# A change to a kernel

A Trainium2 kernel in raw Bass. Each change is traced through the code before it is run; then its result is given, and at the end why.

## The inputs

The reference program's inputs, by name, type and shape:

~~~text
x: float32 [16, 56, 128]
ctx_1024: float32 [16, 1500, 128]
L0_xattn_Wq: float32 [128, 128]
L0_xattn_bq: float32 [128]
L0_xattn_Wk: float32 [128, 128]
L0_xattn_bk: float32 [128]
L0_xattn_Wv: float32 [128, 128]
L0_xattn_bv: float32 [128]
L0_xattn_Wo: float32 [128, 128]
L0_ffn_w_gate: float32 [384, 128]
L0_ffn_w_up: float32 [384, 128]
L0_ffn_w_down: float32 [128, 384]
L1_xattn_Wq: float32 [128, 128]
L1_xattn_Wk: float32 [128, 128]
L1_xattn_Wv: float32 [128, 128]
L1_xattn_gru_wih: float32 [384, 128]
L1_xattn_gru_whh: float32 [384, 128]
L1_xattn_gru_bih: float32 [384]
L1_xattn_gru_bhh: float32 [384]
L1_xattn_slot_norm_w: float32 [128]
L1_xattn_input_norm_w: float32 [128]
L1_ffn_Wg: float32 [8, 128, 512]
L1_ffn_Wu: float32 [8, 128, 512]
L1_ffn_Wd: float32 [8, 512, 128]
~~~

## The kernel

This version passes the check below. Parts that the changes do not touch are left out, as marked.

~~~python
from contextlib import ExitStack
import numpy as np
import concourse.bass as bass
from concourse import mybir
F32 = mybir.dt.float32
F16 = mybir.dt.float16
I32 = mybir.dt.int32
ALU = mybir.AluOpType
ACT = mybir.ActivationFunctionType
AX = mybir.AxisListType
D = 128
BATCH = 16
TOK = 56
T = BATCH * TOK
HALF = T // 2
CTX = 1500
CH = 125
NCH = CTX // CH
HEADS, HD = 16, 8
GROUPS = 4
GH = HEADS // GROUPS
GR = GH * HD
GW = GH * TOK
COLS = HEADS * TOK
MAXT = COLS // 128
KCOLS = 500
NK = CTX // KCOLS
# ... lines 28 to 30 left out
W_SCALE = 8.0
SHIFT_SCALE = 64.0
# ... lines 33 to 50 left out
def wait(engine, semaphore, value):
    if isinstance(value, int) and value <= 0:
        return
    engine.wait_ge(semaphore, value)
# ... lines 55 to 58 left out
def build(nc, dram, out):
    with ExitStack() as ctx:
        def sbuf(name, shape, dt=F32, stack=ctx):
            return stack.enter_context(nc.sbuf_tensor(name, shape, dt))
        def sem(name):
            return ctx.enter_context(nc.semaphore(name))
        ps = ctx.enter_context(nc.psum_tensor("ps", [128, 8, 512], F32))
        MAXB, OUTB, MISC = 4, 6, 7
# ... lines 67 to 70 left out
        ctx_hi = sbuf("ctx_hi", [128, BATCH, CTX], F16)
        ctx_lo = sbuf("ctx_lo", [128, BATCH, CTX], F16)
# ... lines 73 to 76 left out
        sd = sbuf("sd", [128, GW])
        rstd = sbuf("rstd", [128, GW])
        row_sq = sbuf("row_sq", [CH, BATCH, NCH])
        w0T = sbuf("w0T", [128, 9, 128])
        ident32 = sbuf("ident32", [128, 128])
# ... lines 82 to 90 stand in the diff
        wv_hi = sbuf("wv_hi", [128, 128], F16, stack=sa)
        wv_lo = sbuf("wv_lo", [128, 128], F16, stack=sa)
        bq_rep = sbuf("bq_rep", [3 * GR, GROUPS], stack=sa)
        bias_qkv = sbuf("bias_qkv", [128, 3], stack=sa)
        bk_scaled = sbuf("bk_scaled", [128, 1], stack=sa)
        head_mask = sbuf("head_mask", [128, HEADS], stack=sa)
        slot_mask = sbuf("slot_mask", [3 * GR, GH], stack=sa)
# ... lines 98 to 104 stand in the diff
        qdiag = [sbuf(f"qdiag{p}", [128, COLS], F16, stack=sa) for p in range(2)]
        q_rep = sbuf("q_rep", [3 * GR, GROUPS, T], F16, stack=sa)
        q_hi = sbuf("q_hi", [128, T], F16, stack=sa)
        v_aug = [sbuf(f"v_aug{p}", [128, NCH, GROUPS, VAUG], stack=sa) for p in range(2)]
        probs = [sbuf(f"probs{p}", [128, COLS], stack=sa) for p in range(3)]
        out_raw = sbuf("out_raw", [128, BATCH, GW], stack=sa)
        tile_max = sbuf("tile_max", [128, MAXT, NK], stack=sa)
        early = out_raw[:].rearrange("p b w -> p (b w)")
        normed = early[:, 0:T]
# ... lines 114 to 125 stand in the diff
        rms_inv = sbuf("rms_inv", [CH, BATCH, NCH])
        row_scale = sbuf("row_scale", [CH, BATCH, NCH])
# ... lines 128 to 151 left out
        query_hi = sbuf("query_hi", [128, T], F16, stack=sc)
        query_lo = sbuf("query_lo", [128, T], F16, stack=sc)
# ... lines 154 to 162 left out
        first_square = sbuf("first_square", [128, GW], stack=sc)
# ... lines 164 to 178 left out
        silu, hidden = ([ffn32[:, 2 * W1 + HALF * (RING * k + i):][:, 0:HALF] for i in range(RING)] for k in range(2))
        w1_hi, w1_lo = ([ffn16[:, W1 * (3 * k + i):][:, 0:W1] for i in range(3)] for k in range(2))
        hidden_hi, hidden_lo = ([ffn16[:, 6 * W1 + HALF * (RING * k + i):][:, 0:HALF] for i in range(RING)] for k in range(2))
        x_hi, x_lo = (ffn16[:, 6 * W1 + HALF * 2 * RING + T * k:][:, 0:T] for k in range(2))
# ... lines 183 to 189 left out
        magic_ready, constants = sem("magic_ready"), sem("constants")
        ready = sem("ready")
        wk_split = sem("wk_split")
        ln_mean, ln_centred, ln_squared, ln_var, ln_sd, ln_rstd, ln_spread, ln_out = (
            sem("ln_" + n) for n in ("mean", "centred", "squared", "var", "sd", "rstd", "spread", "out"))
        q_ready, q_hi_done, q_lo_done = sem("q_ready"), sem("q_hi_done"), sem("q_lo_done")
        q_built, qdiag_built = sem("q_built"), sem("qdiag_built")
        k_ready, k_hi_done, k_lo_done = sem("k_ready"), sem("k_hi_done"), sem("k_lo_done")
        stack_loaded = [sem(f"stack_loaded{p}") for p in range(2)]
        v_ready, v_done = sem("v_ready"), sem("v_done")
        max_ready, max_done = sem("max_ready"), sem("max_done")
        neg_done, pair_hi_done, pair_done = sem("neg_done"), sem("pair_hi_done"), sem("pair_done")
# ... lines 202 to 220 left out
        c_scores, c_maxed, c_biased, c_exped, c_summed, c_inverted, c_weighted, c_attended = (
            sem("c_" + n) for n in ("scores", "maxed", "biased", "exped", "summed", "inverted", "weighted", "attended"))
# ... lines 223 to 232 left out
        h_ready, silu_done, hidden_done, h_hi_done, h_lo_done, h_used, x4_done = (
# ... lines 234 to 243 stand in the diff
        TENSOR_AT = dict(sums=15, turn=18, gates=19, means=24, spread=30, project=30)
        SCALAR_AT = dict(copy=15, tanh=16, cand=18, hi=26)
        VECTOR_AT = dict(rows=14, hidden=19, slots=20, root=24, normed=27, lo=28)
# ... lines 247 to 249 left out
        def schedule(half, it, slots, unit, stages, unit_last=False):
            for slot in slots:
                if unit is not None and not unit_last:
                    unit(slot)
                for offset, for_queries, work in stages:
# ... lines 255 to 260 left out
                    if pair < 0:
                        pair += PAIRS
                        if isinstance(it, int) and it == 0:
# ... lines 264 to 266 left out
                    if of_half < 0 or (for_queries and isinstance(of_it, int) and of_it == ITERS - 1):
                        continue
                    work((of_half * ITERS + of_it) * PAIRS + pair, (of_half * (ITERS - 1) + of_it) * PAIRS + pair, of_half, pair)
                if unit is not None and unit_last:
                    unit(slot)
        def iterations(engine, unit_of, stages, before_drain=None, unit_last=False):
# ... lines 273 to 278 left out
            if before_drain is not None:
# ... lines 280 to 283 left out
        PICKS = (MAXB, 2)
        PROJ = (MISC, MAXB)
        NORMS = [(xT[:], probs[0][:], probs[1][:], normed)] + 3 * [(xT[:], centred_b, squared_b, stream[:])]
        shift_psum = [ps[:, MAXB + p, :].bitcast(F16) for p in range(2)]
        def landed(b, p, dmas):
# ... lines 289 to 297 stand in the diff
            return t[:].unsqueeze(2).to_broadcast([128, 3 * FFN0 // WBLOCK, WBLOCK])
        def by_batches(engine, first, last, body):
            with engine.Fori(0, (last - first) // 2) as turn:
                b = turn * 2 + first
                body(b, first % 2)
# ... lines 303 to 310 stand in the diff
        later_list = [(slot_w[:], "slot_w"), (wv1[:], "wv1"), (wihT[:], "wihT"), (whhT[:], "whhT"), (norm_w[:], "norm_w"), (gru_b[:], "gru_b")]
        LATER = 16 * len(later_list)
        @block.sync
        def _(sp):
# ... lines 315 to 320 left out
            def stack(b, p):
                wait(sp, k_hi_done, NK * (b + 1))
                wait(sp, k_lo_done, NK * (b + 1))
# ... lines 324 to 330 stand in the diff
            load(0, 0)
            for dst, name in k_list:
                sp.dma_start(dst, dram[name]).then_inc(k_params, 16)
            for dst, name in param_list:
# ... lines 335 to 337 left out
            def turn(b, p):
                load(b + 2, p)
                stack(b, p)
                if isinstance(b, int) and b == 0:
# ... lines 342 to 345 left out
            by_batches(sp, 2, 14, turn)
# ... lines 347 to 371 left out
        def _(pool):
            def split(b, p):
                if not (isinstance(b, int) and b < 2):
                    pool.wait_ge(ctx_loaded[p], landed(b, p, 1))
                    nc.gpsimd.tensor_copy(ctx_hi[:, b, :], ctx32[:]).then_inc(ctx_split_hi, 1)
                pool.wait_ge(ctx_split_hi, b + 1)
                nc.gpsimd.tensor_tensor(ctx_lo[:, b, :], ctx32[:], ctx_hi[:, b, :], ALU.subtract).then_inc(ctx_split, 1)
            def plain_queries(b, p):
                wait(pool, max_ready, UNITS * (b - 1))
                nc.gpsimd.tensor_tensor(
                    qdiag[p][:].rearrange("p (h t) -> p h t", h=HEADS),
                    q_hi[:, bass.ts(b, TOK)].unsqueeze(1).to_broadcast([128, HEADS, TOK]),
                    head_mask[:].unsqueeze(2).to_broadcast([128, HEADS, TOK]), ALU.mult).then_inc(qdiag_built, 1)
            def stacked_queries(b, p):
                wait(pool, scores_ready, NCH * (b - 1))
                rows = 3 * GR
                for g in range(GROUPS):
                    last = nc.gpsimd.tensor_tensor(
                        qstack[p][0:rows, GW * g:GW * (g + 1)].rearrange("p (s t) -> p s t", s=GH),
# ... lines 391 to 426 left out
            by_batches(pool, 2, 14, turn)
# ... lines 428 to 432 left out
            nc.gpsimd.tensor_scalar(last_sig, last_sig, MAGIC_16, None, ALU.subtract).then_inc(pool_step, 1)
# ... lines 434 to 440 left out
            def unit_of(half, it):
                def unit(slot):
# ... lines 443 to 446 left out
                    if isinstance(it, int) and it == 0:
# ... lines 448 to 466 left out
            for u in range(UNITS_F):
# ... lines 468 to 470 left out
                nc.gpsimd.tensor_tensor(hidden_lo[i], hidden[i], hidden_hi[i], ALU.subtract).then_inc(h_lo_done, 1)
        @block.scalar
        def _(act):
# ... lines 474 to 477 left out
            def layernorm_sd(n):
                _, centred, squared, _ = NORMS[n]
                for h in range(2):
                    act.wait_ge(ln_centred, 2 * n + h + 1)
                    nc.scalar.activation(squared[:, bass.ts(h, HALF)], centred[:, bass.ts(h, HALF)], ACT.Square).then_inc(ln_squared, 1)
                act.wait_ge(ln_var, n + 1)
                wait(act, ln_rstd, n)
                nc.scalar.activation(sd[:], ps[:, 2, 0:GW], ACT.Sqrt, bias=eps_ln[:]).then_inc(ln_sd, 1)
            def exp(b, c):
                act.wait_ge(scores_ready, NCH * b + c + 1)
                wait(act, pv_done, NCH * b + c - 2)
                nc.scalar.activation(probs[c % 3][0:CH, :].rearrange("p (k w) -> p k w", k=2),
                                     score_tile(c)[0:CH], ACT.Exp,
# ... lines 491 to 500 stand in the diff
                wait(act, pv_done, NCH * (b - 1))
                src = ps[0:CH, MISC, :].rearrange("p (n r) -> p n r", r=GR)
# ... lines 503 to 514 stand in the diff
                if b == 0:
                    act.wait_ge(ready, 2)
                    layernorm_sd(0)
                    act.wait_ge(constants, 1)
                    k_high(0, 0, 0)
                    k_high(0, 0, 1)
            act.wait_ge(params, PARAMS)
            for i in range(2):
                act.wait_ge(q_ready, i + 1)
                nc.scalar.activation(q_hi[:, bass.ts(i, HALF)], ps[:, i, 0:HALF], ACT.Identity,
                                     bias=bias_qkv[:, 0:1]).then_inc(q_hi_done, 1)
            for i in range(2 * GROUPS):
                act.wait_ge(q_ready, i + 3)
                g, h = i // 2, i % 2
                nc.scalar.activation(q_rep[:, g, bass.ts(h, HALF)], ps[0:3 * GR, (2 + i) % 4, 0:HALF], ACT.Identity,
# ... lines 530 to 550 stand in the diff
            act.wait_ge(merged_ready, 1)
            nc.scalar.activation(to_query[:], ps[:, 6, 0:128], ACT.Copy, scale=norm_w[:, 0:1])
            nc.scalar.activation(to_gates[:], ps[:, 6, 128:512], ACT.Copy, scale=norm_w[:, 1:2]).then_inc(weighted, 1)
            for i in range(2 * F0 * 2):
                act.wait_ge(f_ready, i + 1)
                dst = (gate, up)[i // (2 * F0)]
                nc.scalar.copy(dst[:, i % (2 * F0) // 2, bass.ts(i % 2, HALF)], ps[:, i % 6, 0:HALF]).then_inc(f_copied, 1)
# ... lines 558 to 561 left out
            def rounded_here(n, k, t, done):
                act.wait_ge(scale_done, k + 1)
                nc.scalar.activation(t, t, ACT.Identity, bias=magic[:, 0:1], scale=q_inv[:, k:k + 1]).then_inc(act_step, 1)
                act.wait_ge(act_step, 2 * n + 1)
                nc.scalar.activation(t, t, ACT.Identity, bias=magic[:, 1:2]).then_inc(act_step, 1)
# ... lines 567 to 578 left out
            for h in range(2):
                act.wait_ge(first_ready, h + 1)
                nc.scalar.activation(query_hi[:, bass.ts(h, HALF)], ps[:, 6 + h, 0:HALF], ACT.Copy, scale=norm_w[:, 1:2]).then_inc(first_hi, 1)
# ... lines 582 to 584 left out
            def unit_of(half, it):
                def unit(slot):
                    b, k = divmod(slot, SLOTS)
                    n = (half * ITERS + it) * UNITS_C + b
                    if k == 0:
                        act.wait_ge(c_biased, n + 1)
                        if not (isinstance(n, int) and n < 4):
# ... lines 592 to 623 left out
            def silu_of(u):
                act.wait_ge(h_ready, u + 1)
                wait(act, hidden_done, u - RING + 1)
                nc.scalar.activation(silu[u % RING], ps[:, 2 * (u % 2), 0:HALF], ACT.Silu, scale=1.0 / W1_SCALE).then_inc(silu_done, 1)
# ... lines 628 to 637 left out
        def _(dve):
            def layernorm(n, after_squares=None, after_roots=None):
                src, centred, _, dst = NORMS[n]
                for h in range(2):
                    at = bass.ts(h, HALF)
                    dve.wait_ge(ln_mean, 2 * n + h + 1)
                    nc.vector.tensor_tensor(centred[:, at], src[:, at], ps[:, h, 0:HALF], ALU.subtract).then_inc(ln_centred, 1)
                if after_squares:
                    after_squares()
                dve.wait_ge(ln_sd, n + 1)
                nc.vector.reciprocal(rstd[:], sd[:]).then_inc(ln_rstd, 1)
                if after_roots:
                    after_roots()
                for h in range(2):
# ... lines 652 to 661 stand in the diff
                    dve.wait_ge(max_ready, UNITS * b + u + 1)
                    if u == 0:
# ... lines 664 to 678 stand in the diff
                nc.vector.tensor_copy(qstack[p][3 * GR:STACK_ROWS, :], shift_psum[p][3 * GR:STACK_ROWS, 0:COLS]).then_inc(shift_done, 1)
# ... lines 680 to 692 stand in the diff
            nc.vector.memset(magic[:, 1:2], -MAGIC).then_inc(magic_ready, 1)
            nc.vector.memset(ps[:, OUTB, :], 0.0).then_inc(ready, 1)
# ... lines 695 to 697 left out
            def step(instruction, semaphore, value):
                instruction.then_inc(semaphore, 1)
# ... lines 700 to 713 stand in the diff
            step(nc.vector.tensor_scalar(w0_scale[:], w0_scale[:], 1.0 / 7.0, 1e-12, ALU.mult, ALU.max), w0_step, 2)
            nc.vector.reciprocal(w0_inv[:], w0_scale[:]).then_inc(w0_step, 1)
            for i in range(2 * GROUPS):
                g, h = i // 2, i % 2
                dve.wait_ge(q_hi_done, i + 3)
                rows = slice(2 * GR, 3 * GR)
# ... lines 720 to 739 stand in the diff
                dve.wait_ge(ctx_split, BATCH)
                dve.wait_ge(row_sq_done, BATCH)
                nc.vector.reciprocal(a, ps[:, PICKS[h] + 1, 0:HALF]).then_inc(rden_done, 1)
                dve.wait_ge(rden_done, h + 1)
                nc.vector.tensor_tensor(b, ps[:, PICKS[h], 0:HALF], a, ALU.mult).then_inc(attn_done, 1)
                dve.wait_ge(attn_done, h + 1)
                nc.vector.tensor_scalar(a, b, bias_qkv[:, 2:3], None, ALU.add).then_inc(attn_bias_done, 1)
            normalise(0)
            evacuate_output(15)
            for h in range(2):
# ... lines 750 to 752 left out
                nc.vector.tensor_tensor(xT[:, bass.ts(h, HALF)], xT[:, bass.ts(h, HALF)], ps[:, PROJ[h], 0:HALF], ALU.add).then_inc(x1_done, 1)
# ... lines 754 to 759 left out
            layernorm(1, row_norms)
# ... lines 761 to 765 left out
            def scale_of(k, parts):
                if parts > 1:
                    chain(nc.vector.reduce_max(amax[:, k:k + 1], amax_part[:, k, 0:parts], AX.X))
                nc.vector.tensor_scalar(amax_diag[:], ident32[:], (amax if parts > 1 else amax_part[:, :, 0])[:, k:k + 1], None, ALU.mult).then_inc(amax_diag_done, 1)
                dve.wait_ge(amax_spread, k + 1)
                chain(nc.vector.reduce_max(amax_all[:, k:k + 1], ps[:, 7, 0:128], AX.X))
# ... lines 772 to 774 left out
            def rounded(k, t, done, value):
                chain(nc.vector.tensor_scalar(t, t, q_inv[:, k:k + 1], MAGIC, ALU.mult, ALU.add))
                nc.vector.tensor_scalar(t, t, MAGIC, q_scale[:, k:k + 1], ALU.subtract, ALU.mult).then_inc(done, 1)
                dve.wait_ge(done, value)
            def part_max(k, i, t):
                chain(nc.vector.tensor_reduce(amax_part[:, k, i:i + 1], t, AX.X, ALU.max, apply_absolute_value=True))
            def copied_maxima(k, t):
                for i in range(2 * F0):
                    dve.wait_ge(f_copied, (k - 1) * 2 * F0 + i + 1)
                    part_max(k, i, t[:, i // 2, bass.ts(i % 2, HALF)])
# ... lines 785 to 795 left out
            for f in range(F0 - 1):
                dve.wait_ge(sig_done, f + 1)
                chain(nc.vector.tensor_scalar(sig[:, f, :], sig[:, f, :], MAGIC_16, MAGIC_16 + TOP_16, ALU.add, ALU.min))
                chain(nc.vector.scalar_tensor_tensor(out=gate[:, f, :], in0=sig[:, f, :], scalar=MAGIC_16, in1=gate[:, f, :], op0=ALU.subtract, op1=ALU.mult))
# ... lines 800 to 813 left out
            for h in range(2):
                dve.wait_ge(down_ready, h + 1)
                nc.vector.tensor_tensor(xT[:, bass.ts(h, HALF)], xT[:, bass.ts(h, HALF)], ps[:, h, 0:HALF], ALU.add).then_inc(x2_done, 1)
            dve.wait_ge(x2_done, 2)
            def first_mean_squares():
                dve.wait_ge(ln_rstd, 3)
                nc.vector.tensor_tensor(first_square[:], ps[:, 2, 0:GW], rstd[:], ALU.mult).then_inc(first_sq, 1)
                dve.wait_ge(first_sq, 1)
                nc.vector.tensor_tensor(first_square[:], first_square[:], rstd[:], ALU.mult).then_inc(first_sq, 1)
            layernorm(2, None, first_mean_squares)
# ... lines 824 to 830 left out
            nc.vector.tensor_tensor(halves_of(squared_b), halves_of(centred_b), ps[:, 4:6, 0:HALF], ALU.mult).then_inc(first_slots, 1)
            for h in range(2):
                dve.wait_ge(first_hi, h + 1)
                nc.vector.scalar_tensor_tensor(out=query_lo[:, bass.ts(h, HALF)], in0=ps[:, 6 + h, 0:HALF], scalar=norm_w[:, 1:2],
                                               in1=query_hi[:, bass.ts(h, HALF)], op0=ALU.mult, op1=ALU.subtract).then_inc(first_done, 1)
            dve.wait_ge(rms_inv_done, 2)
            def logits_shift(half, it, b):
# ... lines 838 to 842 left out
                nc.vector.tensor_reduce(c_max[i][:].rearrange("p (k c) -> p k c", k=2), wide, AX.X, ALU.max).then_inc(c_maxed, 1)
# ... lines 844 to 847 left out
            def weights(n, half, b):
# ... lines 849 to 851 left out
                nc.vector.reduce_sum(c_sum[i][:], c_prob[b % 4][:], AX.X).then_inc(c_summed, 1)
# ... lines 853 to 889 left out
            def new_slots(m, k, half, pair):
                slots = slots_of(half, pair)
                dve.wait_ge(cand_done, m + 1)
                step(nc.vector.tensor_tensor(t[:, 4, :], slots, t[:, 3, :], ALU.subtract), g_step, 4 * m + 3)
# ... lines 894 to 910 left out
            def query_low(m, k, half, pair):
                at = bass.ts(half * PAIRS + pair, PT)
                dve.wait_ge(qc_hi, k + 1)
                nc.vector.scalar_tensor_tensor(out=query_lo[:, at], in0=ps[:, QUERY, 256:256 + PT], scalar=norm_w[:, 1:2], in1=query_hi[:, at],
                                               op0=ALU.mult, op1=ALU.subtract).then_inc(qc_done, 1)
            iterations(dve, unit_of, [
                (VECTOR_AT["rows"], False, update_rows), (VECTOR_AT["hidden"], False, hidden_part), (VECTOR_AT["slots"], False, new_slots),
                (VECTOR_AT["slots"], True, slot_squares), (VECTOR_AT["root"], True, root_guess), (VECTOR_AT["normed"], True, normed_slots),
# ... lines 919 to 923 left out
            def weights_low(e):
                dve.wait_ge(w1_hi_done, e + 1)
                nc.vector.scalar_tensor_tensor(out=w1_lo[e % 3], in0=w1_f32[e % 2], scalar=W1_SCALE, in1=w1_hi[e % 3],
                                               op0=ALU.mult, op1=ALU.subtract).then_inc(w1_lo_done, 1)
# ... lines 928 to 930 left out
            layernorm(3, lambda: weights_high(0), lambda: weights_low(0))
# ... lines 932 to 934 left out
            nc.vector.tensor_tensor(x_lo, stream[:], x_hi, ALU.subtract).then_inc(x_lo_done, 1)
            for u in range(UNITS_F):
# ... lines 937 to 939 left out
                nc.vector.scalar_tensor_tensor(out=hidden[i], in0=silu[i], scalar=1.0 / W1_SCALE, in1=ps[:, 2 * (u % 2) + 1, 0:HALF],
# ... lines 941 to 946 left out
            for h in range(2):
                dve.wait_ge(h_used, UNITS_F)
                nc.vector.scalar_tensor_tensor(out=xT[:, bass.ts(h, HALF)], in0=ps[:, 4 + h, 0:HALF], scalar=1.0 / W1_SCALE,
                                               in1=xT[:, bass.ts(h, HALF)], op0=ALU.mult, op1=ALU.add).then_inc(x4_done, 1)
        @block.tensor
        def _(pe):
            def layernorm(n, after_variance=None):
                src, _, squared, _ = NORMS[n]
                for i in range(2):
                    nc.tensor.matmul(ps[:, i, 0:HALF], ones_mean[:], src[:, bass.ts(i, HALF)], start=True, stop=True).then_inc(ln_mean, 1)
                pe.wait_ge(ln_squared, 2 * (n + 1))
                for i in range(4):
                    last = nc.tensor.matmul(ps[32 * i:32 * i + 32, 2, 0:GW], ones_mean[:, 0:32], squared[:, bass.ts(i, GW)], start=True, stop=True)
                last.then_inc(ln_var, 1)
                if after_variance:
                    after_variance()
                pe.wait_ge(ln_rstd, n + 1)
                for i in range(4):
                    last = nc.tensor.matmul(ps[:, 3 + i // 2, bass.ts(i % 2, GW)], spread[:, i, :], rstd[:], start=True, stop=True)
                    if i % 2:
                        last.then_inc(ln_spread, 1)
            def keys(b, j):
                if j == 0:
                    wait(pe, ctx_split, b + 1)
                    wait(pe, v_done, NV * b)
                else:
                    pe.wait_ge(k_lo_done, NK * b + j)
                rhs_hi, rhs_lo = (t[:, b, bass.ts(j, KCOLS)] for t in (ctx_hi, ctx_lo))
                for i, (w, r) in enumerate(((wk_hi, rhs_hi), (wk_lo, rhs_hi), (wk_hi, rhs_lo))):
                    last = nc.tensor.matmul(ps[:, MISC, 0:KCOLS], w[:], r, start=(i == 0), stop=(i == 2))
                last.then_inc(k_ready, 1)
            def values(b, f):
                if f == 0:
                    pe.wait_ge(k_lo_done, NK * (b + 1))
                else:
                    pe.wait_ge(v_done, NV * b + f)
                for i in range(VCH):
                    l_hi, l_lo = (t[:, b, bass.ts(VCH * f + i, CH)] for t in (ctx_hi, ctx_lo))
                    for k, (l, w) in enumerate(((l_hi, wv_hi), (l_hi, wv_lo), (l_lo, wv_hi))):
                        last = nc.tensor.matmul(ps[0:CH, MISC, bass.ts(i, D)], l, w[:], start=(k == 0), stop=(k == 2))
                last.then_inc(v_ready, 1)
            def maxima(b, p, units):
                for u in units:
                    t, j = u % MAXT, u // MAXT
                    wait(pe, max_done, UNITS * b + u - 1)
                    if u == 0:
                        wait(pe, qdiag_built, b + 1)
                    if u == 1:
                        wait(pe, shift_done, b)
# ... lines 996 to 1020 stand in the diff
                    pe.wait_ge(q_built, b + 1)
                    pe.wait_ge(shift_done, b + 1)
                wait(pe, exp_done, NCH * b + c - 1)
                for g in range(GROUPS):
                    last = nc.tensor.matmul(ps[0:CH, 2 * (c % 2) + g // 2, bass.ts(g % 2, GW)],
                                            kstack[p][0:STACK_ROWS, g, bass.ts(c, CH)],
                                            qstack[p][0:STACK_ROWS, bass.ts(g, GW)], start=True, stop=True)
                last.then_inc(scores_ready, 1)
            def weigh(b, p, c):
                if c == 0:
                    wait(pe, out_done, b)
                    pe.wait_ge(v_done, NV * (b + 1))
                pe.wait_ge(exp_done, NCH * b + c + 1)
                three = (GH - 1) * TOK
                for g in range(GROUPS):
                    nc.tensor.matmul(ps[GR * g:GR * g + (GH - 1) * HD + 1, OUTB, 0:three], v_aug[p][0:CH, c, g, HD:],
                                     probs[c % 3][0:CH, GW * g:GW * g + three], start=(c == 0), stop=(c == NCH - 1),
                                     skip_group_check=True)
                for g in range(GROUPS):
                    last = nc.tensor.matmul(ps[GR * g:GR * g + HD + 1, OUTB, three:GW], v_aug[p][0:CH, c, g, 0:HD + 1],
                                            probs[c % 3][0:CH, GW * g + three:GW * (g + 1)], start=False,
                                            stop=(c == NCH - 1), skip_group_check=True)
                last.then_inc(pv_done, 1)
            def first_keys():
                pe.wait_ge(constants, 1)
                keys(0, 0)
            pe.wait_ge(first_params, 16 * len(first_list))
            layernorm(0, first_keys)
            keys(0, 1)
# ... lines 1050 to 1056 stand in the diff
                if i == 2:
                    pe.wait_ge(q_hi_done, 2)
                nc.tensor.matmul(ps[0:3 * GR, (2 + i) % 4, 0:HALF], wq_rep[:, g, :], normed[:, bass.ts(h, HALF)],
                                 start=True, stop=True).then_inc(q_ready, 1)
                if i == 1:
# ... lines 1062 to 1068 stand in the diff
                    for i in range(9):
                        last = nc.tensor.transpose(ps[:, i // 3, bass.ts(i % 3, 128)], w0[:, i // 3, bass.ts(i % 3, 128)], ident32[:])
# ... lines 1071 to 1084 stand in the diff
                                        start=(s == 0), stop=(s == GH - 1))
                if s == GH - 1:
                    last.then_inc(picked, 1)
# ... lines 1088 to 1102 stand in the diff
                for s in range(GH):
                    pick_rows(1, k, s)
# ... lines 1105 to 1107 left out
            layernorm(1)
# ... lines 1109 to 1119 left out
            for i in range(4 * F0):
# ... lines 1121 to 1124 left out
                nc.tensor.matmul(ps[:, i % 6, 0:HALF], w0T[:, 3 * m + i % (2 * F0) // 2, :], stream[:, bass.ts(i % 2, HALF)],
# ... lines 1126 to 1131 left out
            for h in range(2):
                for f in range(F0):
                    last = nc.tensor.matmul(ps[:, h, 0:HALF], w0T[:, 6 + f, :], gate[:, f, bass.ts(h, HALF)], start=(f == 0), stop=(f == F0 - 1))
                last.then_inc(down_ready, 1)
            pe.wait_ge(x2_done, 2)
            layernorm(2)
            pe.wait_ge(ln_out, 6)
            pe.wait_ge(first_inv, 2)
            for i in range(4):
                last = nc.tensor.matmul(ps[:, 4 + i // 2, bass.ts(i % 2, GW)], spread[:, i, :], first_square[:], start=True, stop=True)
# ... lines 1142 to 1144 left out
            for h in range(2):
                nc.tensor.matmul(ps[:, 6 + h, 0:HALF], to_query[:], squared_b[:, bass.ts(h, HALF)], start=True, stop=True).then_inc(first_ready, 1)
            pe.wait_ge(first_done, 1)
            def unit_of(half, it):
                def unit(slot):
                    b, k = divmod(slot, SLOTS)
                    n = (half * ITERS + it) * UNITS_C + b
                    if isinstance(n, int) and n == 1 and k == 0:
                        pe.wait_ge(first_done, 2)
                        pe.wait_ge(merged, 2)
                    if k == 0:
                        wait(pe, c_exped, n - 1)
                        if b % 2 == 0 and not (isinstance(it, int) and it == 0):
# ... lines 1158 to 1210 left out
            layernorm(3)
            def product(bank, w, w_at, x_high, x_low, first, last):
# ... lines 1213 to 1216 left out
            def hidden_of(u):
# ... lines 1218 to 1223 left out
                product(ps[:, 2 * h + 1, 0:HALF], e % 3, FFN1 + 128 * f, x_hi[:, at], x_lo[:, at], True, True).then_inc(h_ready, 1)
# ... lines 1225 to 1293 left out
~~~

## The check

Each version is built for the chip and then run in the instruction-level simulator with its race detector on. The run must end, and the outputs must be finite and agree with the reference within bounds. A version can fail by a data race, a semaphore race, a deadlock, NaN or inf, wrong values, a read of memory that it has not written, or a refusal by the build. The simulator fills memory that was never written with NaN and refuses most reads of bytes that still belong to an earlier tile.

## Change 1, to the kernel above

~~~diff
--- before.py
+++ after.py
@@ -82,9 +82,6 @@
         sa = ExitStack()
         w0_scale = sbuf("w0_scale", [128, 3 * FFN0 // WBLOCK], stack=sa)
         w0_inv = sbuf("w0_inv", [128, 3 * FFN0 // WBLOCK], stack=sa)
-        wqT = sbuf("wqT", [128, 128], stack=sa)
-        wkT = sbuf("wkT", [128, 128], stack=sa)
-        wvT = sbuf("wvT", [128, 128], stack=sa)
         woT = sbuf("woT", [128, 128], stack=sa)
         wk_hi = sbuf("wk_hi", [128, 128], F16, stack=sa)
         wk_lo = sbuf("wk_lo", [128, 128], F16, stack=sa)
@@ -98,7 +95,7 @@
         ident = sbuf("ident", [128, 128], F16, stack=sa)
         ctx32 = sbuf("ctx32", [128, CTX], stack=sa)
         rows_in = sbuf("rows_in", [128, NCH * D], stack=sa)
-        k_hi = sbuf("k_hi", [128, CTX], F16, stack=sa)
+        k_hi = [sbuf(f"k_hi{p}", [128, CTX], F16, stack=sa) for p in range(2)]
         k_lo = sbuf("k_lo", [128, CTX], F16, stack=sa)
         kstack = [sbuf(f"kstack{p}", [128, GROUPS, CTX], F16, stack=sa) for p in range(2)]
         qstack = [sbuf(f"qstack{p}", [128, COLS], F16, stack=sa) for p in range(2)]
@@ -114,12 +111,13 @@
         w0 = early[:, T:T + 3 * FFN0].rearrange("p (m i) -> p m i", m=3)
         w0_blocks = early[:, T:T + 3 * FFN0].rearrange("p (k i) -> p k i", i=WBLOCK)
         wq_rep = early[:, 2048:2048 + 3 * 128].rearrange("p (g r) -> p g r", g=GROUPS)
+        wqT, wkT, wvT = (early[:, 2432 + 128 * i:2432 + 128 * (i + 1)] for i in range(3))
         attended = [t[:, 0:T] for t in (ctx32, rows_in)]
         rows_sq = rows_in[0:CH].rearrange("p (c d) -> p c d", c=NCH)
         free_stack = kstack[0][:].rearrange("p g c -> p (g c)").bitcast(F32)
         pick = free_stack[:, 0:512].rearrange("p (s f) -> p s f", s=GH)
         pick_sum = free_stack[:, 512:1024].rearrange("p (s f) -> p s f", s=GH)
-        neg_max = sbuf("neg_max", [128, MAXT], stack=sa)
+        neg_max = [ps[:, MAXB + p, 504:504 + MAXT] for p in range(2)]
         neg_pair = sbuf("neg_pair", [128, MAXT, 2], F16, stack=sa)
         sa.close()
         ctx_rows = sbuf("ctx_rows", [CH, BATCH // 2, NCH, D + 1])
@@ -234,10 +232,14 @@
             sem(n) for n in ("h_ready", "silu_done", "hidden_done", "h_hi_done", "h_lo_done", "h_used", "x4_done"))
         w1_hi_done, w1_lo_done, x_hi_done, x_lo_done = (sem(n) for n in ("w1_hi_done", "w1_lo_done", "x_hi_done", "x_lo_done"))
         UNITS = MAXT * NK
-        PER_STEP = [1, 2, 2, 2, 1, 2, 3, 2, 2, 2, 2, 0]
-        assert sum(PER_STEP) == UNITS and len(PER_STEP) == NCH
-        FIRST_UNIT = [sum(PER_STEP[:c]) for c in range(NCH + 1)]
-        JOBS = {1: ("k", 1), 4: ("k", 2), 7: ("v", 0), 9: ("v", 1), 11: ("v", 2)}
+        FIRST_STEPS = [2, 2, 2, 2, 2, 2, 2, 2, 2, 2, 1, 0]
+        FIRST_VALUES = {7: 0, 9: 1, 11: 2}
+        PER_STEP = [2, 2, 2, 2, 2, 2, 2, 2, 1, 1, 1, 2]
+        AHEAD = 10
+        UNITS_AHEAD = sum(PER_STEP[AHEAD:])
+        assert sum(PER_STEP) == UNITS == sum(FIRST_STEPS) and len(PER_STEP) == NCH
+        KEYS_AT = {9: (2, 0), 11: (2, 1), 1: (1, 2)}
+        VALUES_AT = {3: 0, 5: 1, 7: 2}
         FOLDS = 7
         STACK_DMAS = 3 * GROUPS
         UPD, TURN, GATES, QUERY = 4, 5, 6, 7
@@ -289,9 +291,16 @@
             return 8 * dmas * b + (16 if p == 0 else 8) * dmas
         def halves_of(t):
             return t.rearrange("p (k w) -> p k w", k=2)
-        def halves(c):
-            units = list(range(FIRST_UNIT[c], FIRST_UNIT[c + 1]))
+        def step_units(steps, c):
+            if steps is PER_STEP and c < AHEAD:
+                first = UNITS_AHEAD + sum(PER_STEP[:c])
+            else:
+                first = sum(steps[0 if steps is not PER_STEP else AHEAD:c])
+            return list(range(first, first + steps[c]))
+        def halves(units):
             return units[:(len(units) + 1) // 2], units[(len(units) + 1) // 2:]
+        def others(b, p, steps):
+            return (b + steps, p if steps == 2 else 1 - p)
         def score_tile(c):
             return ps[:, 2 * (c % 2):2 * (c % 2) + 2, 0:2 * GW]
         def blocks(t):
@@ -303,8 +312,8 @@
                 body(b + 1, (first + 1) % 2)
         block = ctx.enter_context(nc.Block())
         first_list = [(xT[:], "xT"), (ones_mean[:], "ones_mean"), (spread[:], "spread")]
-        k_list = [(wkT[:], "wkT"), (wvT[:], "wvT"), (bias_qkv[:], "bias_qkv")]
-        param_list = [(wqT[:], "wqT"), (head_mask[:], "head_mask"), (wq_rep, "wq_rep"), (bq_rep[:], "bq_rep"),
+        k_list = [(wkT, "wkT"), (wvT, "wvT"), (bias_qkv[:], "bias_qkv")]
+        param_list = [(wqT, "wqT"), (head_mask[:], "head_mask"), (wq_rep, "wq_rep"), (bq_rep[:], "bq_rep"),
                       (slot_mask[:], "slot_mask"), (ident32[:], "ident"), (w0, "w0"), (ones[:], "ones"), (woT[:], "woT")]
         param_list += [(t[3 * GR:STACK_ROWS].rearrange("p g c -> p (g c)"), "shift_rows") for t in kstack]
         PARAMS = 16 * len(param_list)
@@ -324,7 +333,7 @@
                 wait(sp, scores_ready, NCH * (b - 1))
                 for g in range(GROUPS):
                     rows = slice(GR * g, GR * (g + 1))
-                    for r, src in ((0, k_hi), (1, k_lo), (2, k_hi)):
+                    for r, src in ((0, k_hi[p]), (1, k_lo), (2, k_hi[p])):
                         sp.dma_start(kstack[p][GR * r:GR * (r + 1), g, :], src[rows, :]).then_inc(stack_loaded[p], 16)
             for dst, name in first_list:
                 sp.dma_start(dst, dram[name]).then_inc(first_params, 16)
@@ -491,10 +500,10 @@
                                      scale=float(HD) ** -0.5 / W_SCALE).then_inc(exp_done, 1)
             def k_high(b, p, j):
                 act.wait_ge(k_ready, NK * b + j + 1)
-                wait(act, max_ready, UNITS * b)
-                if not (isinstance(b, int) and b == 0):
-                    wait(act, stack_loaded[1 - p], landed(b - 1, 1 - p, STACK_DMAS))
-                nc.scalar.activation(k_hi[:, bass.ts(j, KCOLS)], ps[:, MISC, 0:KCOLS], ACT.Identity,
+                if not (isinstance(b, int) and b < 2):
+                    wait(act, max_ready, UNITS * (b - 1))
+                    wait(act, stack_loaded[p], landed(b - 2, p, STACK_DMAS))
+                nc.scalar.activation(k_hi[p][:, bass.ts(j, KCOLS)], ps[:, MISC, 0:KCOLS], ACT.Identity,
                                      bias=bk_scaled[:]).then_inc(k_hi_done, 1)
             def v_evacuate(b, p, f):
                 act.wait_ge(v_ready, NV * b + f + 1)
@@ -503,12 +512,6 @@
                 dst = v_aug[p][0:CH, VCH * f:VCH * (f + 1)].rearrange("p c g r -> p (c g) r")
                 nc.scalar.activation(dst[:, :, HD + 1:], src[:, :, 0:GR - HD], ACT.Copy, scale=1.0 / W_SCALE)
                 nc.scalar.activation(dst[:, :, 0:HD], src[:, :, GR - HD:], ACT.Copy, scale=1.0 / W_SCALE).then_inc(v_done, 1)
-            def prepare(b, p, c, keys=True):
-                kind, i = JOBS.get(c, (None, 0))
-                if kind == "k" and keys:
-                    k_high(b, p, i)
-                if kind == "v":
-                    v_evacuate(b, p, i)
             for b in range(2):
                 act.wait_ge(ctx_loaded[b], 16)
                 nc.scalar.copy(ctx_hi[:, b, :], ctx32[:]).then_inc(ctx_split_hi, 1)
@@ -530,21 +533,28 @@
                                      bias=bq_rep[:, g:g + 1]).then_inc(q_hi_done, 1)
             k_high(0, 0, 2)
             for c in range(NCH):
-                prepare(0, 0, c, False)
+                if c in FIRST_VALUES:
+                    v_evacuate(0, 0, FIRST_VALUES[c])
                 if c == NCH - 1:
                     load_table(ACT.Exp)
                 if c == 8:
                     act.wait_ge(w0_turned, 3)
                     nc.scalar.copy(w0T[:].rearrange("p (k m) i -> p k (m i)", k=3), ps[:, 0:3, 0:3 * 128]).then_inc(w0_done, 1)
-            def main(b, p):
-                k_high(b + 1, 1 - p, 0)
+            k_high(1, 1, 0)
+            k_high(1, 1, 1)
+            def main(b, p, batches=2):
                 for c in range(NCH):
                     exp(b, c)
-                    prepare(b + 1, 1 - p, c)
+                    if c in KEYS_AT and KEYS_AT[c][0] <= batches:
+                        later, j = KEYS_AT[c]
+                        k_high(*others(b, p, later), j)
+                    if c in VALUES_AT and batches:
+                        v_evacuate(b + 1, 1 - p, VALUES_AT[c])
             main(0, 0)
-            by_batches(act, 1, 15, main)
-            for c in range(NCH):
-                exp(15, c)
+            main(1, 1)
+            by_batches(act, 2, 14, main)
+            main(14, 0, 1)
+            main(15, 1, 0)
             act.wait_ge(row_sq_done, BATCH)
             nc.scalar.activation(row_sq[:], row_sq[:], ACT.Sqrt, bias=eps_rms[0:CH, :], scale=1.0 / D).then_inc(rms_done, 1)
             layernorm_sd(1)
@@ -652,10 +662,12 @@
                     at = bass.ts(h, HALF)
                     dve.wait_ge(ln_spread, 2 * n + h + 1)
                     nc.vector.tensor_tensor(dst[:, at], centred[:, at], ps[:, 3 + h, 0:HALF], ALU.mult).then_inc(ln_out, 1)
-            def k_low(b, j):
+            def k_low(b, p, j):
                 dve.wait_ge(k_hi_done, NK * b + j + 1)
+                if j == 0 and not (isinstance(b, int) and b == 0):
+                    dve.wait_ge(stack_loaded[1 - p], landed(b - 1, 1 - p, STACK_DMAS))
                 nc.vector.scalar_tensor_tensor(out=k_lo[:, bass.ts(j, KCOLS)], in0=ps[:, MISC, 0:KCOLS],
-                                               scalar=bk_scaled[:], in1=k_hi[:, bass.ts(j, KCOLS)],
+                                               scalar=bk_scaled[:], in1=k_hi[p][:, bass.ts(j, KCOLS)],
                                                op0=ALU.add, op1=ALU.subtract).then_inc(k_lo_done, 1)
             def maxima(b, p, units):
                 for u in units:
@@ -664,15 +676,15 @@
                         wait(dve, neg_done, b)
                     nc.vector.reduce_max(tile_max[:, u % MAXT, u // MAXT:u // MAXT + 1], ps[:, MAXB + (u + p) % 2, 0:KCOLS],
                                          AX.X).then_inc(max_done, 1)
-            def shift_halves(b):
+            def shift_halves(b, p):
                 dve.wait_ge(max_done, UNITS * (b + 1))
                 wait(dve, pair_done, b)
-                nc.vector.tensor_reduce(neg_max[:], tile_max[:], AX.X, ALU.max, negate=True).then_inc(neg_done, 1)
+                nc.vector.tensor_reduce(neg_max[p], tile_max[:], AX.X, ALU.max, negate=True).then_inc(neg_done, 1)
                 dve.wait_ge(neg_done, b + 1)
                 wait(dve, shift_ready, b)
-                nc.vector.tensor_scalar(neg_pair[:, :, 0], neg_max[:], 1.0 / SHIFT_SCALE, None, ALU.mult).then_inc(pair_hi_done, 1)
+                nc.vector.tensor_scalar(neg_pair[:, :, 0], neg_max[p], 1.0 / SHIFT_SCALE, None, ALU.mult).then_inc(pair_hi_done, 1)
                 dve.wait_ge(pair_hi_done, b + 1)
-                nc.vector.scalar_tensor_tensor(out=neg_pair[:, :, 1], in0=neg_max[:], scalar=1.0 / SHIFT_SCALE,
+                nc.vector.scalar_tensor_tensor(out=neg_pair[:, :, 1], in0=neg_max[p], scalar=1.0 / SHIFT_SCALE,
                                                in1=neg_pair[:, :, 0], op0=ALU.mult, op1=ALU.subtract).then_inc(pair_done, 1)
             def shift_rows(b, p):
                 dve.wait_ge(shift_ready, b + 1)
@@ -680,13 +692,6 @@
             def evacuate_output(b):
                 wait(dve, pv_done, NCH * (b + 1))
                 nc.vector.tensor_copy(out_raw[:, b, :], ps[:, OUTB, 0:GW]).then_inc(out_done, 1)
-            def prepare(b, p, c, keys=True):
-                maxima(b, p, range(FIRST_UNIT[c], FIRST_UNIT[c + 1]))
-                kind, i = JOBS.get(c, (None, 0))
-                if kind == "k" and keys:
-                    k_low(b, i)
-                if c == NCH - 2:
-                    shift_halves(b)
             nc.vector.memset(eps_ln[:], LN_EPS).then_inc(ready, 1)
             nc.vector.memset(eps_rms[:], RMS_EPS).then_inc(ready, 1)
             nc.vector.memset(magic[:, 0:1], MAGIC)
@@ -700,14 +705,14 @@
                 dve.wait_ge(semaphore, value)
             def split_weights():
                 dve.wait_ge(k_params, 16 * len(k_list))
-                nc.vector.tensor_scalar(wk_hi[:], wkT[:], W_SCALE, None, ALU.mult).then_inc(wk_split, 1)
-                nc.vector.tensor_scalar(wv_hi[:], wvT[:], W_SCALE, None, ALU.mult).then_inc(wk_split, 1)
+                nc.vector.tensor_scalar(wk_hi[:], wkT, W_SCALE, None, ALU.mult).then_inc(wk_split, 1)
+                nc.vector.tensor_scalar(wv_hi[:], wvT, W_SCALE, None, ALU.mult).then_inc(wk_split, 1)
                 nc.vector.tensor_scalar(bk_scaled[:], bias_qkv[:, 1:2], W_SCALE, None, ALU.mult)
                 dve.wait_ge(wk_split, 2)
-                nc.vector.scalar_tensor_tensor(out=wk_lo[:], in0=wkT[:], scalar=W_SCALE, in1=wk_hi[:], op0=ALU.mult, op1=ALU.subtract)
-                nc.vector.scalar_tensor_tensor(out=wv_lo[:], in0=wvT[:], scalar=W_SCALE, in1=wv_hi[:], op0=ALU.mult, op1=ALU.subtract).then_inc(constants, 1)
-            layernorm(0, split_weights, lambda: k_low(0, 0))
-            k_low(0, 1)
+                nc.vector.scalar_tensor_tensor(out=wk_lo[:], in0=wkT, scalar=W_SCALE, in1=wk_hi[:], op0=ALU.mult, op1=ALU.subtract)
+                nc.vector.scalar_tensor_tensor(out=wv_lo[:], in0=wvT, scalar=W_SCALE, in1=wv_hi[:], op0=ALU.mult, op1=ALU.subtract).then_inc(constants, 1)
+            layernorm(0, split_weights, lambda: k_low(0, 0, 0))
+            k_low(0, 0, 1)
             dve.wait_ge(params, PARAMS)
             nc.vector.tensor_copy(ident[:], ident32[:]).then_inc(ready, 1)
             step(nc.vector.tensor_reduce(w0_scale[:], w0_blocks, AX.X, ALU.max, apply_absolute_value=True), w0_step, 1)
@@ -720,20 +725,38 @@
                 dst = q_rep[rows, g, bass.ts(h, HALF)]
                 nc.vector.scalar_tensor_tensor(out=dst, in0=ps[rows, (2 + i) % 4, 0:HALF], scalar=bq_rep[rows, g:g + 1],
                                                in1=dst, op0=ALU.add, op1=ALU.subtract).then_inc(q_lo_done, 1)
-            k_low(0, 2)
+            k_low(0, 0, 2)
             dve.wait_ge(w0_divided, 1)
             nc.vector.tensor_scalar(w0, w0, MAGIC, MAGIC, ALU.add, ALU.subtract).then_inc(w0_step, 1)
             for c in range(NCH):
-                prepare(0, 0, c, False)
+                maxima(0, 0, step_units(FIRST_STEPS, c))
+                if c == NCH - 2:
+                    shift_halves(0, 0)
             shift_rows(0, 0)
-            def main(b, p):
-                k_low(b + 1, 0)
+            k_low(1, 1, 0)
+            maxima(1, 1, range(1))
+            k_low(1, 1, 1)
+            maxima(1, 1, range(1, UNITS_AHEAD))
+            def main(b, p, batches=2):
                 for c in range(NCH):
-                    prepare(b + 1, 1 - p, c)
-                shift_rows(b + 1, 1 - p)
-                evacuate_output(b)
+                    later = 1 if c < AHEAD else 2
+                    if c == AHEAD and batches:
+                        shift_rows(b + 1, 1 - p)
+                        if batches == 2:
+                            k_low(*others(b, p, 2), 0)
+                    if later <= batches:
+                        maxima(*others(b, p, later), step_units(PER_STEP, c))
+                    if c == 0 and not (isinstance(b, int) and b == 0):
+                        evacuate_output(b - 1)
+                    if c == AHEAD - 1 and batches:
+                        shift_halves(b + 1, 1 - p)
+                    if c in KEYS_AT and KEYS_AT[c][1] and KEYS_AT[c][0] <= batches:
+                        k_low(*others(b, p, KEYS_AT[c][0]), KEYS_AT[c][1])
             main(0, 0)
-            by_batches(dve, 1, 15, main)
+            main(1, 1)
+            by_batches(dve, 2, 14, main)
+            main(14, 0, 1)
+            main(15, 1, 0)
             def normalise(h):
                 dve.wait_ge(picked, 2 * (h + 1))
                 a, b = attended[h][:, 0:HALF], attended[h][:, HALF:T]
@@ -996,25 +1019,12 @@
                     if t == 0:
                         wait(pe, k_hi_done, NK * b + j + 1)
                     nc.tensor.matmul(ps[:, MAXB + (u + p) % 2, 0:KCOLS], qdiag[p][:, bass.ts(t, 128)],
-                                     k_hi[:, bass.ts(j, KCOLS)], start=True, stop=True).then_inc(max_ready, 1)
+                                     k_hi[p][:, bass.ts(j, KCOLS)], start=True, stop=True).then_inc(max_ready, 1)
             def shift(b, p):
                 pe.wait_ge(pair_done, b + 1)
                 for t in range(MAXT):
                     last = nc.tensor.transpose(shift_psum[p][3 * GR:STACK_ROWS, bass.ts(t, 128)], neg_pair[:, t, :], ident[:])
                 last.then_inc(shift_ready, 1)
-            def prepare(b, p, c, weigh_last=None, k_jobs=True):
-                first, second = halves(c)
-                maxima(b, p, first)
-                kind, i = JOBS.get(c, (None, 0))
-                if kind == "k" and k_jobs:
-                    keys(b, i)
-                if kind == "v":
-                    values(b, i)
-                if weigh_last:
-                    weigh(*weigh_last)
-                maxima(b, p, second)
-                if c == NCH - 1:
-                    shift(b, p)
             def scores(b, p, c):
                 if c == 0:
                     pe.wait_ge(stack_loaded[p], landed(b, p, STACK_DMAS))
@@ -1050,7 +1060,7 @@
             pe.wait_ge(ln_out, 2)
             pe.wait_ge(params, PARAMS)
             for i in range(2):
-                nc.tensor.matmul(ps[:, i, 0:HALF], wqT[:], normed[:, bass.ts(i, HALF)], start=True, stop=True).then_inc(q_ready, 1)
+                nc.tensor.matmul(ps[:, i, 0:HALF], wqT, normed[:, bass.ts(i, HALF)], start=True, stop=True).then_inc(q_ready, 1)
             for i in range(2 * GROUPS):
                 g, h = i // 2, i % 2
                 wait(pe, q_lo_done, i - 3)
@@ -1062,7 +1072,13 @@
                     keys(0, 2)
             pe.wait_ge(ready, 6)
             for c in range(NCH):
-                prepare(0, 0, c, None, False)
+                first, second = halves(step_units(FIRST_STEPS, c))
+                maxima(0, 0, first)
+                if c in FIRST_VALUES:
+                    values(0, FIRST_VALUES[c])
+                maxima(0, 0, second)
+                if c == NCH - 1:
+                    shift(0, 0)
                 if c == 8:
                     pe.wait_ge(q_lo_done, 2 * GROUPS)
                     pe.wait_ge(w0_rounded, 1)
@@ -1071,14 +1087,33 @@
                         if i % 3 == 2:
                             last.then_inc(w0_turned, 1)
             pe.wait_ge(w0_done, 1)
-            def main(b, p):
-                keys(b + 1, 0)
+            keys(1, 0)
+            maxima(1, 1, range(1))
+            keys(1, 1)
+            maxima(1, 1, range(1, UNITS_AHEAD))
+            def main(b, p, batches=2, also=None):
                 for c in range(NCH):
                     scores(b, p, c)
-                    prepare(b + 1, 1 - p, c, (b, p, c - 1) if c else None)
-                weigh(b, p, NCH - 1)
+                    if c == AHEAD and batches:
+                        shift(b + 1, 1 - p)
+                    later = 1 if c < AHEAD else 2
+                    first, second = halves(step_units(PER_STEP, c) if later <= batches else [])
+                    maxima(*others(b, p, later), first)
+                    if c in KEYS_AT and KEYS_AT[c][0] <= batches:
+                        keys(b + KEYS_AT[c][0], KEYS_AT[c][1])
+                    if c in VALUES_AT and batches:
+                        values(b + 1, VALUES_AT[c])
+                    if c:
+                        weigh(b, p, c - 1)
+                    elif not (isinstance(b, int) and b == 0):
+                        weigh(b - 1, 1 - p, NCH - 1)
+                    maxima(*others(b, p, later), second)
+                    if also:
+                        also(c)
             main(0, 0)
-            by_batches(pe, 1, 15, main)
+            main(1, 1)
+            by_batches(pe, 2, 14, main)
+            main(14, 0, 1)
             def pick_rows(h, k, s):
                 last = nc.tensor.matmul(ps[:, PICKS[h] + k, 0:HALF], (pick, pick_sum)[k][:, s, :],
                                         out_raw[:, BATCH // 2 * h:BATCH // 2 * (h + 1), bass.ts(s, TOK)],
@@ -1088,15 +1123,13 @@
             def project_output(h):
                 pe.wait_ge(attn_bias_done, h + 1)
                 nc.tensor.matmul(ps[:, PROJ[h], 0:HALF], woT[:], attended[h][:, 0:HALF], start=True, stop=True).then_inc(proj_ready, 1)
-            for c in range(NCH):
-                scores(15, 1, c)
-                if c:
-                    weigh(15, 1, c - 1)
+            def first_picks(c):
                 if c == 3:
                     pe.wait_ge(picks_loaded, 32)
                     pe.wait_ge(out_done, BATCH - 1)
                 if 3 <= c < 3 + 2 * GH:
                     pick_rows(0, 1 - (c - 3) // GH, (c - 3) % GH)
+            main(15, 1, 0, first_picks)
             weigh(15, 1, NCH - 1)
             pe.wait_ge(out_done, BATCH)
             for k in (1, 0):
~~~

### Trace

1. The hunks, in order.
   - wqT, wkT and wvT lose their own tensors and become slices of `early`, at 2432 + 128·i.
   - k_hi becomes two buffers. neg_max moves to PSUM, `ps[:, MAXB + p, 504:511]`.
   - The step tables are new: FIRST_STEPS, PER_STEP, AHEAD = 10, KEYS_AT, VALUES_AT, plus `step_units` and `others`.
   - `stack` takes k_hi[p]; `k_high` and `k_low` get new waits; `shift_halves` takes p.
   - ACT, DVE and PE prologues and `main` are rewritten. The loop covers 2..13, with 14 and 15 explicit, and the last weigh and the evacuation slide into the next batch.
   - The PE tail uses `first_picks`.

2. Space and the `early` aliases. out_raw has 16·224 = 3584 columns. normed takes 0:896. w0 is [128, 3, 384], since nine 128-blocks are turned, so it takes 896:2048. wq_rep takes 2048:2432 and the three weights 2432:2816, with no overlap. They are DMA-written through k_list and param_list and read after `k_params` and `params`. The first out_raw write over them is batch 10, long after the q and constants chains. The sa stack grows by 3000 − 1536 − 28 bytes, about 1.4 KiB. The total cannot be formed. Buffers opened after `sa.close()` now lie over slightly shifted neighbours, and the loads that fill them are in lines left out.

3. The unit tables. FIRST_STEPS sums to 20 + 1 = 21. PER_STEP sums to 16 + 1 + 1 + 1 + 2 = 21. UNITS_AHEAD = 3. `step_units(PER_STEP, 10)` = [0], at 11 [1, 2], at 0 [3, 4], at 2 [7, 8], at 5 [13, 14], at 9 [20]. All 21 units appear once. PE's two halves and DVE's whole list name the same units in the same order.

4. Is neg_max legal in PSUM, and free of other data? Columns 504:511 lie past the 500 of a maxima matmul and past the 448 fp32 words that 896 fp16 columns of the transpose fill. The reduce writes fp32, and each later instruction takes only one tensor input from PSUM (neg_pair is in SBUF), as the Trainium skill's PSUM page requires. The DVE write precedes its reads through `neg_done`.

5. The same page makes any two engines in one bank and quadrant collide, whatever the columns. Does PE write bank MAXB+p during `shift_halves`? For main(b, p), DVE runs shift_halves(b+1, 1−p) at c = 9, after `max_done` ≥ 21(b+2), so every maxima matmul of b+1 is finished. PE's next access to banks 4 and 5 is `shift(b+1, 1-p)` at c = 10, which waits `pair_done` ≥ b+2, raised by the last neg_max read. Unit 0 of b+2 comes behind it on PE. In the prologue all 21 units precede shift_halves(0, 0), and PE's `shift(0, 0)` waits for pair_done 1. This closes.

6. Transposed rows against the early units. shift(b+1) fills bank 4+(1−p). Unit 0 of b+2, parity p, uses bank 4+p. Unit 1 uses 4+(1−p) and waits `shift_done` ≥ b+2, raised by shift_rows(b+1). Unit 0's wait, `max_done` ≥ 21(b+2)−1, covers unit 19 of b+1, the last reader of bank 4+p. For batch 1, unit 0 is in bank 5 and unit 1 in bank 4 with shift_done ≥ 1. Ordered.

7. k_hi[p] reuse. k_high(b) overwrites batch b−2. Its readers are the maxima matmuls, k_low and the stack DMAs. `max_ready` ≥ 21(b−1) covers the first. `stack_loaded[p]` ≥ landed(b−2) covers the DMAs, which themselves waited for k_lo_done. For b = 2: 21, and 16·12 = 192. For b = 3: 8·12·1 + 96 = 192 on the other semaphore. Batches 0 and 1 are first uses.

8. k_lo remains single. Removing the old ACT wait on stack(b−1) would expose it, but `k_low` at j = 0 now waits `stack_loaded[1 - p]` ≥ landed(b−1). k_low(b+2, p, 0) names stack(b+1), parity 1−p. j = 1 and 2 follow on the same queue.

9. Bank MISC, one production at a time. Order in a middle trip: keys(b+1, 2) at 1, values(b+1) at 3, 5, 7, keys(b+2, 0) at 9, keys(b+2, 1) at 11. keys j = 0 waits v_done NV(b+2), which counts values(b+1). Each later one waits the previous k_lo_done or v_done. ACT reads before DVE through k_hi_done.

10. Deadlock in a middle trip. At c = 9 ACT's k_high(b+2, 0) follows exp(b, 9), and PE issues keys there with nothing pending on ACT's later work. DVE defers k_low(b+2, 0) to c = 10, after shift_rows, whose transpose PE issues at c = 10 right after scores(b, 10). PE unit 1 and keys(b+2, 1) at c = 11 then need only DVE's c = 10 work. k_low also needs stack(b+1): SP waits k_lo_done 3(b+2), met at c = 1, and scores_ready 12b, met before main(b). Unit 7 needs k_hi_done 3(b+1)+2, from the previous trip; unit 14 at c = 5 needs k_high(b+1, 2) of c = 1.

11. Pool. PE now needs ctx_split b+3 and qdiag_built b+3 inside main(b), not at its end. plain_queries(b+2) waits max_ready 21(b+1), met. stacked_queries(b+2) waits scores_ready 12(b+1), that is, the end of main(b). If that ran before either needed product, PE and Pool would lock. The body of Pool's turn is left out, so its order is not shown. No printed line places it wrongly.

12. The delayed weigh. weigh(b−1, 11) at c = 0 needs exp_done 12b, already issued. DVE's evacuate_output(b−1) follows at c = 0. weigh(b, 0) at c = 1 waits `out_done` ≥ b. exp(b, 2) waits pv_done 12b, met. v_evacuate(b+1) at c = 3 waits pv_done 12b, so v_aug[1−p] is free.

13. qstack rows. shift_rows(b+1) writes qstack[1−p] at c = 10. Its readers are scores(b−1), earlier on PE than the shift whose semaphore is awaited; matmuls complete in program order by the Trainium skill's tensor engine page. Pool writes only rows 0:96.

14. Tail. main(13) gives keys(15, 0), keys(15, 1) and units 0–2. main(14, 0, 1) gives units 3–20, keys(15, 2), the values and the shift. main(15, 1, 0) has empty unit lists, weigh(14, 11), and evacuate_output(14) on DVE. first_picks at c = 3 waits out_done 15, which that evacuation reaches. Banks 4 and 5 are free by then, since scores(15, 0) waited shift_done 16. Final weigh(15, 11) and evacuate_output(15) match.

15. Prologue. PE keys(1, 0), unit 0, keys(1, 1), units 1–2 mirrors DVE k_low, unit 0, k_low, units 1–2 and ACT's two k_high calls. k_low(1, 1, 0) needs stack(0), whose k_lo_done 3 precedes it.

16. Weighing. No printed line yields a fault. The riskiest new access is neg_max in the maxima banks, closed by `pe.wait_ge(pair_done, b + 1)` in `shift`. What stays open is Pool's order and the shifted stack layout, both unseen. The forecast is a pass.

Verdict before the run: it passes the check (chance of passing: 78 in 100).

### Result

The version passed the check. It also gave the right result on a Trainium2 chip.

## Why change 1 passed

A near version failed with a data race:

~~~text
PsumBankConflict: PSUM bank conflict (core 0): DVE WRITE(ps) and the earlier PE WRITE(ps) both use PSUM bank 6, partitions 0-31, and nothing orders them: the earlier instruction is PE instruction #280 and engine DVE is only synchronized with PE instructions through #272.
Prior Instruction I-6128 :  PE Matmult out=[dt.float32@ps_set+3240:[[4096, 9], [1, 56]]] in=[dt.float32@probs2_set+168:[[896, 125], [1, 56]], dt.float32@v_aug0_set+1056:[[1584, 125], [1, 9]]] start_tensor_calc=False stop_tensor_calc=False tile_size=(128, 32) tile_position=(0, 0) 
[cut]
~~~

From that version to this one:

~~~diff
--- before.py
+++ after.py
@@ -118,5 +118,5 @@
         pick = free_stack[:, 0:512].rearrange("p (s f) -> p s f", s=GH)
         pick_sum = free_stack[:, 512:1024].rearrange("p (s f) -> p s f", s=GH)
-        neg_max = ps[:, OUTB, GW:GW + MAXT]
+        neg_max = [ps[:, MAXB + p, 504:504 + MAXT] for p in range(2)]
         neg_pair = sbuf("neg_pair", [128, MAXT, 2], F16, stack=sa)
         sa.close()
@@ -677,13 +677,13 @@
                     nc.vector.reduce_max(tile_max[:, u % MAXT, u // MAXT:u // MAXT + 1], ps[:, MAXB + (u + p) % 2, 0:KCOLS],
                                          AX.X).then_inc(max_done, 1)
-            def shift_halves(b):
+            def shift_halves(b, p):
                 dve.wait_ge(max_done, UNITS * (b + 1))
                 wait(dve, pair_done, b)
-                nc.vector.tensor_reduce(neg_max, tile_max[:], AX.X, ALU.max, negate=True).then_inc(neg_done, 1)
+                nc.vector.tensor_reduce(neg_max[p], tile_max[:], AX.X, ALU.max, negate=True).then_inc(neg_done, 1)
                 dve.wait_ge(neg_done, b + 1)
                 wait(dve, shift_ready, b)
-                nc.vector.tensor_scalar(neg_pair[:, :, 0], neg_max, 1.0 / SHIFT_SCALE, None, ALU.mult).then_inc(pair_hi_done, 1)
+                nc.vector.tensor_scalar(neg_pair[:, :, 0], neg_max[p], 1.0 / SHIFT_SCALE, None, ALU.mult).then_inc(pair_hi_done, 1)
                 dve.wait_ge(pair_hi_done, b + 1)
-                nc.vector.scalar_tensor_tensor(out=neg_pair[:, :, 1], in0=neg_max, scalar=1.0 / SHIFT_SCALE,
+                nc.vector.scalar_tensor_tensor(out=neg_pair[:, :, 1], in0=neg_max[p], scalar=1.0 / SHIFT_SCALE,
                                                in1=neg_pair[:, :, 0], op0=ALU.mult, op1=ALU.subtract).then_inc(pair_done, 1)
             def shift_rows(b, p):
@@ -732,5 +732,5 @@
                 maxima(0, 0, step_units(FIRST_STEPS, c))
                 if c == NCH - 2:
-                    shift_halves(0)
+                    shift_halves(0, 0)
             shift_rows(0, 0)
             k_low(1, 1, 0)
@@ -750,5 +750,5 @@
                         evacuate_output(b - 1)
                     if c == AHEAD - 1 and batches:
-                        shift_halves(b + 1)
+                        shift_halves(b + 1, 1 - p)
                     if c in KEYS_AT and KEYS_AT[c][1] and KEYS_AT[c][0] <= batches:
                         k_low(*others(b, p, KEYS_AT[c][0]), KEYS_AT[c][1])
~~~

The easiest place to break was the scratch `neg_max`. `weigh(b - 1, ...)` and the other `weigh` calls keep PE writing bank OUTB (6) across the batch, while DVE runs `shift_halves(b + 1, 1 - p)` at c = 9. Before its first write that call waits `max_done` ≥ 21(b+2), which orders it after PE's unit 20, and `pair_done` ≥ b+1, which DVE raised itself and which orders nothing newer on PE.

The near version had `ps[:, OUTB, GW:GW + MAXT]`. Its message names a PE write at ps+3240 = 6·512 + 168. v_aug offset 1056 = 8·132 gives c = 8 and group 0, so it is the first matmul of `weigh`'s second loop. At c = 9 PE issues unit 20, three `keys` matmuls, four matmuls of the first loop, then this one. That is eight after unit 20, and 272 + 8 = 280, so #272 is likely unit 20. Disjoint columns do not help: the Trainium skill's PSUM page makes the hazard bank × quadrant.

`neg_max = [ps[:, MAXB + p, 504:504 + MAXT] for p in range(2)]` puts the scratch in a bank whose PE users stand still meanwhile. Every unit of that batch precedes `max_done`. PE's next access to banks 4 and 5 is `shift`, behind `pe.wait_ge(pair_done, b + 1)`, which follows the last read of `neg_max`.

The trace in hindsight. The forecast was right. Step 5 decided it: it asked whether PE writes bank MAXB+p during `shift_halves` and closed that with `max_done` ≥ 21(b+2) before and `pair_done` ≥ b+2 after, which is what the near version lacked in bank 6. Step 4 alone, on free columns, would not have sufficed. Step 11, on Pool's order, rested on left-out lines, as did step 2's remark on buffers opened after `sa.close()`. The pass settles both for the simulator, and the correct chip run agrees for the run made.

To carry over. When scratch moves into unused columns of a PSUM bank, list every PE, ACT and DVE access to that bank × quadrant while the scratch is live, and find the wait before its first write and the one after its last read.
